# A change to a kernel

A Trainium2 kernel in raw Bass. Each change is traced through the code before it is run; then its result is given, and at the end why.

## The inputs

From the reference program:

~~~python
kernel_name = 'mk_adj_preln_d2_adj_512_a20f2c'
_drawn_inputs = setup_inputs
def setup_inputs(seed: int = 0):
    np.random.seed(seed)
    _w = jnp.asarray
    def _rec_inputs():
        import jax
        import jax.numpy as jnp
        _gk = jax.random.key(seed)
        x = -0.0002928 + 1 * jax.random.normal(jax.random.fold_in(_gk, 1), (4096, 512), jnp.float32)
        _a = jax.random.bernoulli(jax.random.fold_in(_gk, 2), 0.00390625, (4096, 4096))
        _a = jnp.logical_or(_a, jnp.swapaxes(_a, -1, -2))
        _a = jnp.logical_or(_a, jnp.eye(4096, dtype=bool))
        _af = _a.astype(jnp.float32)
        _af = _af * jax.random.uniform(jax.random.fold_in(_gk, 3), (4096, 4096), jnp.float32, 0.05, 1)
        adj = _af
        return x, adj
    x, adj = _rec_inputs()
    def _L0_gnn_setup():
        import jax, jax.numpy as jnp
        import numpy as np
        N = 8192
        D = 512
        key = jax.random.key(seed)
        k_h, k_a, k_q, k_k, k_v = jax.random.split(key, 5)
        H = jax.random.normal(k_h, (N, D), dtype=jnp.float32)
        A = jax.random.uniform(k_a, (N, N), dtype=jnp.float32)
        W_Q = jax.random.uniform(k_q, (D, D), dtype=jnp.float32)
        W_K = jax.random.uniform(k_k, (D, D), dtype=jnp.float32)
        W_V = jax.random.uniform(k_v, (D, D), dtype=jnp.float32)
        return {'H': H, 'A': A, 'W_Q': W_Q, 'W_K': W_K, 'W_V': W_V}
    _L0_gnn_all = _L0_gnn_setup()
    _L0_gnn_in = {k: v for k, v in _L0_gnn_all.items() if k in ('W_Q', 'W_K', 'W_V', )}
    del _L0_gnn_all
    def _L1_gnn_setup():
        import jax, jax.numpy as jnp
        import numpy as np
        N, DIN, F, H = (4096, 512, 64, 8)
        EPS = float(np.finfo(np.float64).eps)
        key = jax.random.key(seed)
        ks = jax.random.split(key, 6)
        scale_k = (6.0 / (DIN + F)) ** 0.5
        scale_a = (6.0 / (F + 1)) ** 0.5
        return {'x': jax.random.normal(ks[0], (N, DIN), jnp.float32), 'adj': jax.random.normal(ks[1], (N, N), jnp.float32), 'kernels': jax.random.uniform(ks[2], (H, DIN, F), jnp.float32, -scale_k, scale_k), 'attn_self': jax.random.uniform(ks[3], (H, F), jnp.float32, -scale_a, scale_a), 'attn_neigh': jax.random.uniform(ks[4], (H, F), jnp.float32, -scale_a, scale_a), 'biases': jnp.zeros((H, F), jnp.float32)}
    _L1_gnn_all = _L1_gnn_setup()
    _L1_gnn_in = {k: v for k, v in _L1_gnn_all.items() if k in ('kernels', 'attn_self', 'attn_neigh', 'biases', )}
    del _L1_gnn_all
    return {
        "x": x,
        "adj": adj,
        "L0_gnn_W_Q": _L0_gnn_in["W_Q"],
        "L0_gnn_W_K": _L0_gnn_in["W_K"],
        "L0_gnn_W_V": _L0_gnn_in["W_V"],
        "L1_gnn_kernels": _L1_gnn_in["kernels"],
        "L1_gnn_attn_self": _L1_gnn_in["attn_self"],
        "L1_gnn_attn_neigh": _L1_gnn_in["attn_neigh"],
        "L1_gnn_biases": _L1_gnn_in["biases"],
    }
def setup_inputs(seed=0):
    import zlib
    import numpy as np
    out = dict(_drawn_inputs(seed))
    spreads = {'L1_gnn_biases': (0.0, 0.8)}
    factors = {'L0_gnn_W_Q': 8.0,
     'L0_gnn_W_K': 7.871,
     'L1_gnn_kernels': 8.0,
     'L1_gnn_attn_self': 8.0,
     'L1_gnn_attn_neigh': 8.0}
    for name, (base, spread) in spreads.items():
        noise = np.random.default_rng([zlib.crc32(name.encode()), seed]).standard_normal(out[name].shape)
        drawn = base * np.exp(spread * noise) if base else spread * noise
        out[name] = jnp.asarray(drawn.astype(out[name].dtype))
    for name, factor in factors.items():
        out[name] = (out[name] * factor).astype(out[name].dtype)
    return out
~~~

## The kernel

This version passes the check below. Parts that the changes do not touch are left out, as marked.

~~~python
from contextlib import ExitStack
import numpy as np
import concourse.bass as bass
from concourse import mybir
ALU = mybir.AluOpType
ACT = mybir.ActivationFunctionType
AX = mybir.AxisListType
F32 = mybir.dt.float32
F16 = mybir.dt.float16
P = 128
N, D = 4096, 512
HEADS, F = 8, 64
BLOCKS = N // P
DT = D // P
CHUNK = 512
CHUNKS = N // CHUNK
TPC = CHUNK // P
LN_EPS = 1e-5
SUM_EPS = float(np.finfo(np.float64).eps)
P_SCALE = 2.0 ** 15
G_TOP = 1024.0
G_LEAST = 1e-30
# ... lines 23 to 29 stand in the diff
        self.number = 2 * pair + offset
        self.parity = offset % 2
        self.pair = pair + offset // 2
def ge(eng, sem, value):
    if isinstance(value, int) and value <= 0:
        return
    eng.wait_ge(sem, value)
def hold(eng, held):
    eng.sem_inc(held, 1)
def pipeline(eng, step, lag):
    def static(j):
        step(lambda k: RowBlock(j // 2, j % 2 - k) if 0 <= j - k < BLOCKS else None)
    for j in range(4):
        static(j)
    with eng.Fori(2, BLOCKS // 2) as pair:
        for offset in range(2):
            step(lambda k: RowBlock(pair, offset - k))
    for j in range(BLOCKS, BLOCKS + lag):
        static(j)
def open_allocator(nc, stack, prefix):
    def sb(name, shape, dt=F32):
        return stack.enter_context(nc.sbuf_tensor(prefix + name, shape, dt))
    def ps(name, shape=(P, CHUNK)):
        return stack.enter_context(nc.psum_tensor(prefix + name, list(shape), F32))
    def sem(name):
        return stack.enter_context(nc.semaphore(prefix + name))
# ... lines 56 to 67 left out
        sb, ps, sem = open_allocator(nc, stack, "m_")
# ... lines 69 to 92 left out
def project_rows(nc, kind, ident, rows, weights, res):
    query = kind == QUERY
    with ExitStack() as stack:
        sb, ps, sem = open_allocator(nc, stack, kind[0] + "_")
        xin = sb("xin", [P, 2, D])
        stats = sb("stats", [P, 6])
        mv = sb("mv", [P, 2])
        var = sb("var", [P, 1])
        std = sb("std", [P, 1])
        r0 = sb("r0", [P, 1])
        vrr = sb("vrr", [P, 1])
        corr = sb("corr", [P, 1])
        rstd = sb("rstd", [P, 2])
# ... lines 106 to 112 stand in the diff
        var_ready, std_ready = sem("var_ready"), sem("std_ready")
        norm_ready, h_ready = sem("norm_ready"), sem("h_ready")
        hT_ready, hT_copied, y_ready = sem("hT_ready"), sem("hT_copied"), sem("y_ready")
        stored = [sem("stored0"), sem("stored1")]
        if query:
            gtop = sb("gtop", [P, 1])
            gunit = sb("gunit", [P, 1])
            ginv = sb("ginv", [P, 1])
            gs = sb("gs", [P, D])
            gT = sb("gT", [P, 2, 2, D], F16)
            psG = ps("psG")
            g_step = sem("g_step")
            gs_ready, gT_ready = sem("gs_ready"), sem("gT_ready")
            gT_high, gT_low = sem("gT_high"), sem("gT_low")
            hT_high, hT_low = sem("hT_high"), sem("hT_low")
            h_high, h_low = sem("h_high"), sem("h_low")
        else:
            asn = sb("asn", [P, 2, D])
            fx = sb("fx", [P, 2, GROUPS, FX])
# ... lines 132 to 138 stand in the diff
        block = stack.enter_context(nc.Block())
        x_rows = rows.rearrange("(b p) d -> b p d", p=P)
        @block.sync
        def _(sp):
            if not query:
                sp.dma_start(weights, res["w_dram"].rearrange("(t p) n -> p t n", p=P)).then_inc(w_loaded, 16)
                for i, name in enumerate(("attn_self", "attn_neigh")):
                    sp.dma_start(asn[:, i, :], res[name].partition_broadcast(P)).then_inc(w_loaded, 16)
            def step(at):
                b = at(0)
                ge(sp, h_ready, b.number - 1)
                sp.dma_start(xin[:, b.parity, :], x_rows[b.number]).then_inc(x_loaded[b.parity], 16)
            pipeline(sp, step, 0)
# ... lines 152 to 161 stand in the diff
                        ge(act, h_low, b.number - 1)
# ... lines 163 to 240 stand in the diff
                pool.wait_ge(s, 16 * BLOCKS // 2)
            if not query:
                pool.wait_ge(sT_copied, 2)
                pool.dma_start(res["s_dram"].rearrange("(i q) m -> q i m", i=2), sT[:, :, :]).then_inc(s_stored, 16)
                pool.wait_ge(s_stored, 16)
# ... lines 246 to 324 stand in the diff
        wv = sb("wv", [P, DT, D])
        adj = sb("adj", [P, N])
        scores = sb("scores", [P, N])
        pT_hi = sb("pT_hi", [P, N], F16)
        pT_lo = sb("pT_lo", [P, N], F16)
        gT = sb("gT", [P, 2, 2, D], F16)
        row_scale = sb("row_scale", [P, 2])
        maxes = sb("maxes", [P, CHUNKS])
        neg_max = sb("neg_max", [P, 2])
        sums = sb("sums", [P, 2])
        recip = sb("recip", [P, 1])
# ... lines 336 to 340 left out
        psT = [ps("psT0"), ps("psT1")]
        psU, psV, psY = ps("psU"), ps("psV"), ps("psY")
        wv_loaded, x_loaded, x1_stored = sem("wv_loaded"), sem("x_loaded"), sem("x1_stored")
        adj_loaded = [sem(f"adj_loaded{q}") for q in range(CHUNKS // 2)]
# ... lines 345 to 349 left out
        u_ready, recip_ready, mean_ready = sem("u_ready"), sem("recip_ready"), sem("mean_ready")
        meanT_ready, meanT_copied = sem("meanT_ready"), sem("meanT_copied")
        y_ready, x1_ready = sem("y_ready"), sem("x1_ready")
        held, held_store = sem("held"), sem("held_store")
# ... lines 354 to 360 left out
            def step(at):
                b = at(0)
                ge(sp, scores_ready, CHUNKS * (b.number - 1))
                sp.dma_start(gT[:, b.parity, :, :], res["g_dram"][b.number]).then_inc(g_loaded[b.parity], 16)
                for q in range(CHUNKS // 2):
                    ge(sp, scores_taken, CHUNKS * (b.number - 1) + 2 * q + 2)
                    cols = slice(2 * q * CHUNK, (2 * q + 2) * CHUNK)
                    sp.dma_start(adj[:, cols], adj_rows[b.number, :, cols]).then_inc(adj_loaded[q], 16)
# ... lines 369 to 371 left out
            def step(at):
                a = at(2)
                if a:
                    ge(pool, x1_ready, a.number)
                    pool.wait_ge(mean_ready, a.number + 1)
                    hold(pool, held_store)
                    pool.dma_start(x_in[:, :], x_rows[a.number]).then_inc(x_loaded, 16)
                    pool.wait_ge(x1_ready, a.number + 1)
                    hold(pool, held_store)
                    pool.dma_start(x1_rows[a.number], x1_out[:, :]).then_inc(x1_stored, 16)
# ... lines 382 to 439 left out
            def step(at):
                b, a, z = at(0), at(1), at(2)
                for c in range(CHUNKS):
                    if a:
                        act.wait_ge(pT_ready, CHUNKS * a.number + c + 1)
                        act.activation(pT_hi[:, c * CHUNK:(c + 1) * CHUNK], psT[c % 2][:, :], ACT.Copy,
                                       scale=P_SCALE).then_inc(pT_high, 1)
                    if z and c == 1:
                        act.wait_ge(meanT_ready, z.number + 1)
                        act.activation(mean_hT[:, :], psV[:, :], ACT.Copy).then_inc(meanT_copied, 1)
                if b:
                    act.wait_ge(neg_ready, b.number + 1)
                    act.activation(scores[:, :], scores[:, :], ACT.Exp, bias=neg_max[:, b.parity:b.parity + 1],
                                   accum_out=sums[:, b.parity:b.parity + 1]).then_inc(exp_ready, 1)
            pipeline(act, step, 2)
        @block.vector
        def _(dve):
            def step(at):
# ... lines 458 to 460 left out
                    dve.tensor_copy(row_scale[:, b.parity:b.parity + 1], res["row_scale"][:, bass.ds(b.number, 1)]
                                    ).then_inc(scale_ready, 1)
                    dve.wait_ge(scale_ready, b.number + 1)
                for c in range(CHUNKS):
# ... lines 465 to 480 left out
                    if z and c == 3:
# ... lines 482 to 484 left out
                        dve.tensor_tensor(x1_out[:, :], psY[:, :], x_in[:, :], ALU.add).then_inc(x1_ready, 1)
                if b:
                    dve.wait_ge(scores_taken, CHUNKS * (b.number + 1))
                    dve.tensor_reduce(neg_max[:, b.parity:b.parity + 1], maxes[:, :], AX.X, ALU.max,
                                      negate=True).then_inc(neg_ready, 1)
                if a:
                    dve.wait_ge(exp_ready, a.number + 1)
                    dve.reciprocal(recip[:, :], sums[:, a.parity:a.parity + 1]).then_inc(recip_ready, 1)
                    dve.wait_ge(recip_ready, a.number + 1)
                    dve.wait_ge(u_ready, a.number + 1)
                    ge(dve, meanT_ready, a.number)
                    dve.tensor_scalar(mean_h[:, :], psU[:, :], recip[:, :], 1.0 / P_SCALE, ALU.mult, ALU.mult
# ... lines 497 to 503 stand in the diff
    ACT_HEADS = 2
    VEC_HEADS = GH - ACT_HEADS
    LEAD = 2
# ... lines 507 to 528 stand in the diff
        squared, pool_squared, exped, masked = sem("squared"), sem("pool_squared"), sem("exped"), sem("masked")
# ... lines 530 to 536 stand in the diff
        x1_view = res["x1_dram"].rearrange("(c t p) (g d) -> c g p t d", t=MT, p=P, g=GROUPS)
        y_view = res["out"].rearrange("(c t p) (g d) -> c g p t d", t=MT, p=P, g=GROUPS)
# ... lines 539 to 602 stand in the diff
                                   bias=fx[:, slot, GH * F + a:GH * F + a + 1]).then_inc(squared, 1)
                act.wait_ge(squared, ACT_HEADS * (g + 1))
                act.wait_ge(pool_squared, g + 1)
                act.activation(w[:, slot, :, :], w[:, slot, :, :], ACT.Exp, scale=-1.0).then_inc(exped, 1)
# ... lines 607 to 708 stand in the diff
                            pe.matmul(psO[pair][half][F * i:F * i + F, :], fx[:, slot, F * a:F * a + F],
                                      w[:, slot, a, half * CHUNK:(half + 1) * CHUNK],
                                      start=False, stop=False, skip_group_check=True)
                for half in range(HALVES):
                    for a in range(GH):
                        mm = pe.matmul(psR[half][32 * a:32 * a + 32, :], ones[:, :],
# ... lines 715 to 732 stand in the diff
    fx_dram = nc.dram_tensor("fx_dram", [BLOCKS, P, GROUPS, FX], F32).ap()
    s_dram = nc.dram_tensor("s_dram", [HEADS * BLOCKS, P], F32).ap()
    with nc.sbuf_tensor("ident", [P, P], F32) as ident:
        make_identity(nc, ident)
        with ExitStack() as stack:
            def resident(name, shape, dt):
                return stack.enter_context(nc.sbuf_tensor(name, shape, dt))
            res = {"x": x, "adj": adj, "w_v": wv, "g_dram": g_dram, "x1_dram": x1_dram,
# ... lines 741 to 744 left out
            with nc.sbuf_tensor("m_sb", [P, DT, D], F32) as m_sb, nc.semaphore("row_scale_ready") as ready:
# ... lines 746 to 749 left out
        with nc.sbuf_tensor("wk1_sb", [P, DT, D], F32) as wk1_sb:
# ... lines 751 to 774 left out
~~~

## The check

Each version is built for the chip and then run in the instruction-level simulator with its race detector on. The run must end, and the outputs must be finite and agree with the reference within bounds. A version can fail by a data race, a semaphore race, a deadlock, NaN or inf, wrong values, a read of memory that it has not written, or a refusal by the build. The simulator fills memory that was never written with NaN and refuses most reads of bytes that still belong to an earlier tile.

## Change 1, to the kernel above

~~~diff
--- before.py
+++ after.py
@@ -23,7 +23,7 @@
 GROUPS = 2
 GH = HEADS // GROUPS
 MC = 1024
-FX = GH * F + 2 * GH
+FX = GH * F + GH
 QUERY, GRAPH = "query", "graph"
 class RowBlock:
     def __init__(self, pair, offset):
@@ -106,7 +106,8 @@
         shift = sb("shift", [P, 2])
         h = sb("h", [P, 2, D])
         hT = sb("hT", [P, 2, D])
-        psT, psY = ps("psT"), ps("psY")
+        psT = [ps("psT0"), ps("psT1")]
+        psY = [ps("psY0"), ps("psY1")]
         x_loaded = [sem("x_loaded0"), sem("x_loaded1")]
         w_loaded = sem("w_loaded")
         dve_stat = sem("dve_stat")
@@ -132,7 +133,7 @@
             s_all = sb("s_all", [P, HEADS, BLOCKS])
             sT = sb("sT", [P, 2, P])
             prod = sb("prod", [P, 2, D])
-            feats_copied, prod_ready, sn_ready = sem("feats_copied"), sem("prod_ready"), sem("sn_ready")
+            feats_copied, prod_ready, s_ready = sem("feats_copied"), sem("prod_ready"), sem("s_ready")
             record_ready = sem("record_ready")
             sT_ready, sT_copied, s_stored = sem("sT_ready"), sem("sT_copied"), sem("s_stored")
         held, held_store = sem("held"), sem("held_store")
@@ -152,10 +153,23 @@
         @block.scalar
         def _(act):
             def step(at):
-                b, a = at(0), at(1)
+                b, a, z = at(0), at(1), at(2)
                 if b:
                     act.wait_ge(var_ready, b.number + 1)
                     act.activation(std[:, :], var[:, :], ACT.Sqrt).then_inc(std_ready, 1)
+                if a:
+                    act.wait_ge(hT_ready, a.number + 1)
+                    ge(act, y_ready, a.number - 1)
+                    if query:
+                        ge(act, hT_low, a.number - 1)
+                    act.activation(hT[:, a.parity, :], psT[a.parity][:, :], ACT.Copy).then_inc(hT_copied, 1)
+                if z and not query:
+                    act.wait_ge(y_ready, z.number + 1)
+                    ge(act, stored[z.parity], 16 * z.pair)
+                    act.activation(fx[:, z.parity, :, 0:GH * F],
+                                   psY[z.parity][:, :].rearrange("p (g f) -> p g f", g=GROUPS),
+                                   ACT.Copy).then_inc(feats_copied, 1)
+                if b:
                     act.wait_ge(norm_ready, b.number + 1)
                     ge(act, hT_ready, b.number - 1)
                     if query:
@@ -163,78 +177,69 @@
                     act.activation(h[:, b.parity, :], xin[:, b.parity, :], ACT.Relu,
                                    bias=shift[:, b.parity:b.parity + 1],
                                    scale=rstd[:, b.parity:b.parity + 1]).then_inc(h_ready, 1)
-                    act.wait_ge(hT_ready, b.number + 1)
-                    ge(act, y_ready, b.number - 1)
-                    if query:
-                        ge(act, hT_low, b.number - 1)
-                    act.activation(hT[:, b.parity, :], psT[:, :], ACT.Copy).then_inc(hT_copied, 1)
-                if a and query:
-                    act.wait_ge(gT_ready, a.number + 1)
-                    ge(act, stored[a.parity], 16 * a.pair)
-                    act.activation(gT[:, a.parity, 0, :], psG[:, :], ACT.Copy).then_inc(gT_high, 1)
-                if a and not query:
-                    act.wait_ge(y_ready, a.number + 1)
-                    ge(act, stored[a.parity], 16 * a.pair)
-                    act.activation(fx[:, a.parity, :, 0:GH * F], psY[:, :].rearrange("p (g f) -> p g f", g=GROUPS),
-                                   ACT.Copy).then_inc(feats_copied, 1)
-            pipeline(act, step, 1)
+                if z and query:
+                    act.wait_ge(gT_ready, z.number + 1)
+                    ge(act, stored[z.parity], 16 * z.pair)
+                    act.activation(gT[:, z.parity, 0, :], psG[:, :], ACT.Copy).then_inc(gT_high, 1)
+            pipeline(act, step, 2)
             if not query:
+                act.wait_ge(sT_ready, 2)
                 for half in range(2):
-                    act.wait_ge(sT_ready, 2)
-                    act.activation(sT[:, half, :], psT[:, half * P:(half + 1) * P], ACT.Copy).then_inc(sT_copied, 1)
+                    act.activation(sT[:, half, :], psT[0][:, half * P:(half + 1) * P], ACT.Copy).then_inc(sT_copied, 1)
         @block.tensor
         def _(pe):
             ge(pe, w_loaded, 0 if query else 48)
             def step(at):
-                b, a = at(0), at(1)
-                if b:
-                    pe.wait_ge(h_ready, b.number + 1)
-                    ge(pe, hT_copied, b.number)
+                a, z = at(1), at(2)
+                if a:
+                    pe.wait_ge(h_ready, a.number + 1)
+                    ge(pe, hT_copied, a.number - 1)
                     for t in range(DT):
-                        mm = pe.transpose(psT[:, t * P:(t + 1) * P], h[:, b.parity, t * P:(t + 1) * P], ident[:, :])
+                        mm = pe.transpose(psT[a.parity][:, t * P:(t + 1) * P], h[:, a.parity, t * P:(t + 1) * P],
+                                          ident[:, :])
                     mm.then_inc(hT_ready, 1)
-                if a and query:
-                    pe.wait_ge(gs_ready, a.number + 1)
-                    ge(pe, gT_low, a.number)
+                if z and query:
+                    pe.wait_ge(gs_ready, z.number + 1)
+                    ge(pe, gT_low, z.number)
                     for t in range(DT):
                         mm = pe.transpose(psG[:, t * P:(t + 1) * P], gs[:, t * P:(t + 1) * P], ident[:, :])
                     mm.then_inc(gT_ready, 1)
-                if b:
-                    pe.wait_ge(hT_copied, b.number + 1)
-                    ge(pe, gs_ready if query else feats_copied, b.number)
+                if a:
+                    pe.wait_ge(hT_copied, a.number + 1)
+                    ge(pe, gs_ready if query else feats_copied, a.number - 1)
                     for t in range(DT):
-                        mm = pe.matmul(psY[:, :], hT[:, b.parity, t * P:(t + 1) * P], weights[:, t, :],
+                        mm = pe.matmul(psY[a.parity][:, :], hT[:, a.parity, t * P:(t + 1) * P], weights[:, t, :],
                                        start=(t == 0), stop=(t == DT - 1))
                     mm.then_inc(y_ready, 1)
-            pipeline(pe, step, 1)
+            pipeline(pe, step, 2)
             if not query:
-                pe.wait_ge(sn_ready, 2 * BLOCKS)
+                pe.wait_ge(s_ready, BLOCKS)
                 pe.wait_ge(hT_copied, BLOCKS)
                 s_cols = s_all[:, :, :].rearrange("p h b -> p (h b)")
                 for half in range(2):
-                    pe.transpose(psT[:, half * P:(half + 1) * P], s_cols[:, half * P:(half + 1) * P],
+                    pe.transpose(psT[0][:, half * P:(half + 1) * P], s_cols[:, half * P:(half + 1) * P],
                                  ident[:, :]).then_inc(sT_ready, 1)
         @block.gpsimd
         def _(pool):
             def step(at):
-                b, a = at(0), at(1)
-                if b and query:
-                    pool.wait_ge(h_ready, b.number + 1)
-                    pool.tensor_copy(res["h_hi"][:, b.number, :], h[:, b.parity, :]).then_inc(h_high, 1)
-                    pool.wait_ge(h_high, b.number + 1)
-                    pool.tensor_tensor(res["h_lo"][:, b.number, :], h[:, b.parity, :],
-                                       res["h_hi"][:, b.number, :], ALU.subtract).then_inc(h_low, 1)
+                a, z = at(1), at(2)
                 if a and query:
-                    pool.wait_ge(gT_low, a.number + 1)
-                    pool.wait_ge(gT_high, a.number + 1)
+                    pool.wait_ge(h_ready, a.number + 1)
+                    pool.tensor_copy(res["h_hi"][:, a.number, :], h[:, a.parity, :]).then_inc(h_high, 1)
+                    pool.wait_ge(h_high, a.number + 1)
+                    pool.tensor_tensor(res["h_lo"][:, a.number, :], h[:, a.parity, :],
+                                       res["h_hi"][:, a.number, :], ALU.subtract).then_inc(h_low, 1)
+                if z and query:
+                    pool.wait_ge(gT_low, z.number + 1)
+                    pool.wait_ge(gT_high, z.number + 1)
                     hold(pool, held_store)
-                    pool.dma_start(res["g_dram"][a.number], gT[:, a.parity, :, :]).then_inc(stored[a.parity], 16)
-                if a and not query:
-                    pool.wait_ge(feats_copied, a.number + 1)
-                    pool.wait_ge(record_ready, a.number + 1)
+                    pool.dma_start(res["g_dram"][z.number], gT[:, z.parity, :, :]).then_inc(stored[z.parity], 16)
+                if z and not query:
+                    pool.wait_ge(feats_copied, z.number + 1)
+                    pool.wait_ge(record_ready, z.number + 1)
                     hold(pool, held_store)
-                    pool.dma_start(res["fx_dram"][a.number], fx[:, a.parity, :, :]).then_inc(stored[a.parity], 16)
-            pipeline(pool, step, 1)
+                    pool.dma_start(res["fx_dram"][z.number], fx[:, z.parity, :, :]).then_inc(stored[z.parity], 16)
+            pipeline(pool, step, 2)
             if query:
                 pool.wait_ge(h_low, BLOCKS)
             for s in stored:
@@ -246,79 +251,91 @@
         @block.vector
         def _(dve):
             SMALL = 6
-            def step(at):
-                b, a = at(0), at(1)
+            def variance(b):
+                n = b.number
+                dve.wait_ge(x_loaded[b.parity], 16 * (b.pair + 1))
+                dve.bn_stats(stats[:, :], xin[:, b.parity, :]).then_inc(dve_stat, 1)
+                dve.wait_ge(dve_stat, SMALL * n + 1)
+                hold(dve, held)
+                dve.bn_aggr(mv[:, :], stats[:, :]).then_inc(dve_stat, 1)
+                dve.wait_ge(dve_stat, SMALL * n + 2)
+                dve.tensor_scalar(var[:, :], mv[:, 1:2], LN_EPS, None, ALU.add).then_inc(var_ready, 1)
+            def norm(b):
+                n = b.number
+                dve.wait_ge(std_ready, n + 1)
+                dve.reciprocal(r0[:, :], std[:, :]).then_inc(dve_stat, 1)
+                dve.wait_ge(dve_stat, SMALL * n + 3)
+                dve.scalar_tensor_tensor(out=vrr[:, :], in0=r0[:, :], scalar=var[:, :], in1=r0[:, :],
+                                         op0=ALU.mult, op1=ALU.mult).then_inc(dve_stat, 1)
+                dve.wait_ge(dve_stat, SMALL * n + 4)
+                dve.tensor_scalar(corr[:, :], vrr[:, :], -0.5, 1.5, ALU.mult, ALU.add).then_inc(dve_stat, 1)
+                dve.wait_ge(dve_stat, SMALL * n + 5)
+                dve.tensor_tensor(rstd[:, b.parity:b.parity + 1], r0[:, :], corr[:, :], ALU.mult).then_inc(dve_stat, 1)
+                dve.wait_ge(dve_stat, SMALL * n + 6)
+                dve.scalar_tensor_tensor(out=shift[:, b.parity:b.parity + 1], in0=mv[:, 0:1], scalar=-1.0,
+                                         in1=rstd[:, b.parity:b.parity + 1],
+                                         op0=ALU.mult, op1=ALU.mult).then_inc(norm_ready, 1)
+            def scale_g(z):
+                n = z.number
+                dve.wait_ge(y_ready, n + 1)
+                ge(dve, gs_ready, n)
+                dve.tensor_reduce(gtop[:, :], psY[z.parity][:, :], AX.X, ALU.max,
+                                  apply_absolute_value=True).then_inc(g_step, 1)
+                dve.wait_ge(g_step, 3 * n + 1)
+                dve.tensor_scalar(gunit[:, :], gtop[:, :], G_LEAST, 1.0 / G_TOP, ALU.max, ALU.mult).then_inc(g_step, 1)
+                dve.wait_ge(g_step, 3 * n + 2)
+                dve.tensor_scalar(res["row_scale"][:, bass.ds(n, 1)], gunit[:, :], float(D) ** -0.5, None, ALU.mult)\
+                   .then_inc(res["row_scale_ready"], 1)
+                dve.reciprocal(ginv[:, :], gunit[:, :]).then_inc(g_step, 1)
+                dve.wait_ge(g_step, 3 * n + 3)
+                ge(dve, gT_ready, n)
+                dve.tensor_scalar(gs[:, :], psY[z.parity][:, :], ginv[:, :], None, ALU.mult).then_inc(gs_ready, 1)
+            def split_hT(a):
+                n = a.number
+                dve.wait_ge(hT_copied, n + 1)
+                src = hT[:, a.parity, :].rearrange("p (t q) -> p t q", t=DT)
+                dve.tensor_copy(res["hT_hi"][:, :, n, :], src).then_inc(hT_high, 1)
+                dve.wait_ge(hT_high, n + 1)
+                dve.tensor_tensor(res["hT_lo"][:, :, n, :], src, res["hT_hi"][:, :, n, :],
+                                  ALU.subtract).then_inc(hT_low, 1)
+            def split_g(z):
+                dve.wait_ge(gT_high, z.number + 1)
+                dve.tensor_tensor(gT[:, z.parity, 1, :], psG[:, :], gT[:, z.parity, 0, :],
+                                  ALU.subtract).then_inc(gT_low, 1)
+            def attention_terms(z):
+                n = z.number
+                if isinstance(n, int) and n == 0:
+                    dve.wait_ge(w_loaded, 48)
+                dve.wait_ge(feats_copied, n + 1)
+                ge(dve, s_ready, n)
+                ge(dve, record_ready, n)
+                for i in range(2):
+                    dve.tensor_tensor(prod[:, i, :].rearrange("p (g f) -> p g f", g=GROUPS),
+                                      fx[:, z.parity, :, 0:GH * F],
+                                      asn[:, i, :].rearrange("p (g f) -> p g f", g=GROUPS),
+                                      ALU.mult).then_inc(prod_ready, 1)
+                dve.wait_ge(prod_ready, 2 * n + 1)
+                dve.tensor_reduce(s_all[:, :, n], prod[:, 0, :].rearrange("p (h f) -> p h f", h=HEADS),
+                                  AX.X, ALU.add).then_inc(s_ready, 1)
+                dve.wait_ge(prod_ready, 2 * n + 2)
+                dve.tensor_reduce(fx[:, z.parity, :, GH * F:FX],
+                                  prod[:, 1, :].rearrange("p (g h f) -> p g h f", g=GROUPS, h=GH),
+                                  AX.X, ALU.add, negate=True).then_inc(record_ready, 1)
+            def step(at):
+                b, a, z = at(0), at(1), at(2)
                 if b:
-                    n = b.number
-                    dve.wait_ge(x_loaded[b.parity], 16 * (b.pair + 1))
-                    dve.bn_stats(stats[:, :], xin[:, b.parity, :]).then_inc(dve_stat, 1)
-                    dve.wait_ge(dve_stat, SMALL * n + 1)
-                    hold(dve, held)
-                    dve.bn_aggr(mv[:, :], stats[:, :]).then_inc(dve_stat, 1)
-                    dve.wait_ge(dve_stat, SMALL * n + 2)
-                    dve.tensor_scalar(var[:, :], mv[:, 1:2], LN_EPS, None, ALU.add).then_inc(var_ready, 1)
-                    dve.wait_ge(std_ready, n + 1)
-                    dve.reciprocal(r0[:, :], std[:, :]).then_inc(dve_stat, 1)
-                    dve.wait_ge(dve_stat, SMALL * n + 3)
-                    dve.scalar_tensor_tensor(out=vrr[:, :], in0=r0[:, :], scalar=var[:, :], in1=r0[:, :],
-                                             op0=ALU.mult, op1=ALU.mult).then_inc(dve_stat, 1)
-                    dve.wait_ge(dve_stat, SMALL * n + 4)
-                    dve.tensor_scalar(corr[:, :], vrr[:, :], -0.5, 1.5, ALU.mult, ALU.add).then_inc(dve_stat, 1)
-                    dve.wait_ge(dve_stat, SMALL * n + 5)
-                    dve.tensor_tensor(rstd[:, b.parity:b.parity + 1], r0[:, :], corr[:, :], ALU.mult).then_inc(dve_stat, 1)
-                    dve.wait_ge(dve_stat, SMALL * n + 6)
-                    dve.scalar_tensor_tensor(out=shift[:, b.parity:b.parity + 1], in0=mv[:, 0:1], scalar=-1.0,
-                                             in1=rstd[:, b.parity:b.parity + 1],
-                                             op0=ALU.mult, op1=ALU.mult).then_inc(norm_ready, 1)
+                    variance(b)
+                if z and query:
+                    scale_g(z)
+                if b:
+                    norm(b)
+                if z and not query:
+                    attention_terms(z)
                 if a and query:
-                    n = a.number
-                    dve.wait_ge(y_ready, n + 1)
-                    ge(dve, gs_ready, n)
-                    dve.tensor_reduce(gtop[:, :], psY[:, :], AX.X, ALU.max,
-                                      apply_absolute_value=True).then_inc(g_step, 1)
-                    dve.wait_ge(g_step, 3 * n + 1)
-                    dve.tensor_scalar(gunit[:, :], gtop[:, :], G_LEAST, 1.0 / G_TOP, ALU.max, ALU.mult).then_inc(g_step, 1)
-                    dve.wait_ge(g_step, 3 * n + 2)
-                    dve.tensor_scalar(res["row_scale"][:, bass.ds(n, 1)], gunit[:, :], float(D) ** -0.5, None, ALU.mult)\
-                       .then_inc(res["row_scale_ready"], 1)
-                    dve.reciprocal(ginv[:, :], gunit[:, :]).then_inc(g_step, 1)
-                    dve.wait_ge(g_step, 3 * n + 3)
-                    ge(dve, gT_ready, n)
-                    dve.tensor_scalar(gs[:, :], psY[:, :], ginv[:, :], None, ALU.mult).then_inc(gs_ready, 1)
-                if b and query:
-                    n = b.number
-                    dve.wait_ge(hT_copied, n + 1)
-                    src = hT[:, b.parity, :].rearrange("p (t q) -> p t q", t=DT)
-                    dve.tensor_copy(res["hT_hi"][:, :, n, :], src).then_inc(hT_high, 1)
-                    dve.wait_ge(hT_high, n + 1)
-                    dve.tensor_tensor(res["hT_lo"][:, :, n, :], src, res["hT_hi"][:, :, n, :],
-                                      ALU.subtract).then_inc(hT_low, 1)
-                if a and query:
-                    n = a.number
-                    dve.wait_ge(gT_high, n + 1)
-                    dve.tensor_tensor(gT[:, a.parity, 1, :], psG[:, :], gT[:, a.parity, 0, :],
-                                      ALU.subtract).then_inc(gT_low, 1)
-                if a and not query:
-                    n = a.number
-                    if isinstance(n, int) and n == 0:
-                        dve.wait_ge(w_loaded, 48)
-                    dve.wait_ge(feats_copied, n + 1)
-                    feats = fx[:, a.parity, :, 0:GH * F]
-                    for i in range(2):
-                        dve.tensor_tensor(prod[:, i, :].rearrange("p (g f) -> p g f", g=GROUPS), feats,
-                                          asn[:, i, :].rearrange("p (g f) -> p g f", g=GROUPS),
-                                          ALU.mult).then_inc(prod_ready, 1)
-                    dve.wait_ge(prod_ready, 2 * n + 1)
-                    dve.tensor_reduce(s_all[:, :, n], prod[:, 0, :].rearrange("p (h f) -> p h f", h=HEADS),
-                                      AX.X, ALU.add).then_inc(sn_ready, 1)
-                    dve.wait_ge(prod_ready, 2 * n + 2)
-                    dve.tensor_reduce(fx[:, a.parity, :, GH * F + GH:FX],
-                                      prod[:, 1, :].rearrange("p (g h f) -> p g h f", g=GROUPS, h=GH),
-                                      AX.X, ALU.add).then_inc(sn_ready, 1)
-                    dve.wait_ge(sn_ready, 2 * n + 2)
-                    dve.tensor_scalar(fx[:, a.parity, :, GH * F:GH * F + GH],
-                                      fx[:, a.parity, :, GH * F + GH:FX], -1.0, None, ALU.mult).then_inc(record_ready, 1)
-            pipeline(dve, step, 1)
+                    split_hT(a)
+                if z and query:
+                    split_g(z)
+            pipeline(dve, step, 2)
 def attend(nc, ident, res):
     with ExitStack() as stack:
         sb, ps, sem = open_allocator(nc, stack, "a_")
@@ -497,7 +514,8 @@
                                       ).then_inc(mean_ready, 1)
             pipeline(dve, step, 2)
 def aggregate(nc, ident, res):
-    KS = 4
+    KS = 8
+    AS = 4
     MT = MC // P
     HALVES = MC // CHUNK
     PAIRS = GH // 2
@@ -507,22 +525,22 @@
     FAR = 1e19
     with ExitStack() as stack:
         sb, ps, sem = open_allocator(nc, stack, "w_")
-        adjT = sb("adjT", [P, KS, MC])
-        far = sb("far", [P, MC])
+        far = sb("far", [P, AS, MC])
         fx = sb("fx", [P, KS, FX])
         s_rows = sb("s_rows", [P, 2, GH, MC])
         w = sb("w", [P, KS, GH, MC])
-        zeros = sb("zeros", [P, CHUNK], F16)
+        zeros = sb("zeros", [P, P], F16)
         ones = sb("ones", [P, 32])
         bias = sb("bias", [P, HEADS * F])
         outT = sb("outT", [P, PAIRS + 1, MC])
-        x1 = sb("x1", [P, MT, GH * F])
         y = sb("y", [P, MT, GH * F])
+        x1 = outT[:, 0:PAIRS, :].rearrange("p a m -> p (a m)").rearrange("p (t d) -> p t d", t=MT)
         recip = sb("recip", [P, MT, GH])
         psO = [[ps(f"psO{p}{half}") for half in range(HALVES)] for p in range(PAIRS)]
         psR = [ps(f"psR{half}") for half in range(HALVES)]
         psN = [ps("psN0"), ps("psN1")]
-        k_loaded = [sem(f"k_loaded{i}") for i in range(KS)]
+        adj_loaded = [sem(f"adj_loaded{i}") for i in range(AS)]
+        fx_loaded = [sem(f"fx_loaded{i}") for i in range(KS)]
         s_loaded, bias_loaded, x1_loaded = sem("s_loaded"), sem("bias_loaded"), sem("x1_loaded")
         const_ready = sem("const_ready")
         far_ready, diff_ready = sem("far_ready"), sem("diff_ready")
@@ -530,7 +548,7 @@
         w_used = sem("w_used")
         outT_copied, nat_ready, nat_taken = sem("outT_copied"), sem("nat_ready"), sem("nat_taken")
         eps_added, recip_ready, biased, y_ready = sem("eps_added"), sem("recip_ready"), sem("biased"), sem("y_ready")
-        y_stored = sem("y_stored")
+        y_stored, held = sem("y_stored"), sem("held")
         block = stack.enter_context(nc.Block())
         adjT_view = res["adjT"].rearrange("(b p) (c m) -> b c p m", p=P, m=MC)
         s_view = res["s_dram"].rearrange("(g h b) m -> g h (b m)", g=GROUPS, h=GH)
@@ -539,64 +557,54 @@
         BANKS = (PAIRS + 1) * HALVES
         PARTS = GROUPS * (N // MC)
         TURNS = BLOCKS // KS
-        def sweep(eng, step, first=None, middle=None, late=None):
-            def turn_of(o, c, group, turn):
+        def nothing(*_):
+            pass
+        def sweep(eng, step, tile=nothing, first=nothing, late=nothing, last=nothing):
+            def turn_of(o, c, group, turn, behind=nothing):
                 for slot in range(KS):
                     u = TURNS * o + turn
                     step(o, c, group, KS * turn + slot, slot, u, KS * u + slot)
+                    behind(slot)
             def part(c, group):
                 o = GROUPS * c + group
-                if first:
-                    first(o, c, group)
-                with eng.Fori(0, TURNS // 2) as turn:
+                first(o, c, group)
+                with eng.Fori(0, TURNS - 2) as turn:
                     turn_of(o, c, group, turn)
-                if middle:
-                    middle(o, c, group)
-                with eng.Fori(TURNS // 2, TURNS - 1) as turn:
-                    turn_of(o, c, group, turn)
-                if late:
-                    late(o, c, group)
+                before = not isinstance(o, int) or o > 0
+                turn_of(o, c, group, TURNS - 2, lambda t: tile(o - 1, t) if before else None)
+                if before:
+                    late(o - 1, c - 1 + group, 1 - group)
                 turn_of(o, c, group, TURNS - 1)
-            for group in range(GROUPS):
-                part(0, group)
-            with eng.Fori(1, N // MC) as c:
-                for group in range(GROUPS):
-                    part(c, group)
-        def exists(q):
-            return not isinstance(q, int) or q >= 0
+                if before:
+                    last(o - 1, c - 1 + group, 1 - group)
+            part(0, 0)
+            with eng.Fori(0, N // MC - 1) as c:
+                part(c, 1)
+                part(c + 1, 0)
+            part(N // MC - 1, 1)
         @block.sync
         def _(sp):
             sp.dma_start(bias[:, :], res["biases"].partition_broadcast(P)).then_inc(bias_loaded, 16)
-            def store_y(q, c, group):
-                sp.wait_ge(y_ready, q + 1)
-                sp.dma_start(y_view[c, group], y[:, :, :]).then_inc(y_stored, 16)
             def load_x1(q, c, group):
-                ge(sp, y_ready, q)
+                sp.wait_ge(nat_ready, MT * (q + 1))
                 sp.dma_start(x1[:, :, :], x1_view[c, group]).then_inc(x1_loaded, 16)
             def first(o, c, group):
-                if exists(o - 2):
+                if not (isinstance(o, int) and o < 2):
                     sp.wait_ge(w_used, KS + BLOCKS * (o - 1))
                 sp.dma_start(s_rows[:, group, :, :],
                              s_view[group, :, bass.ds(c * MC, MC)].partition_broadcast(P)).then_inc(s_loaded, 16)
             def step(o, c, group, k, slot, u, g):
+                sp.wait_ge(masked, g + 1)
+                sp.dma_start(far[:, slot % AS, :], adjT_view[k, c]).then_inc(adj_loaded[slot % AS], 16)
                 sp.wait_ge(w_used, g + 1)
-                sp.dma_start(adjT[:, slot, :], adjT_view[k, c]).then_inc(k_loaded[slot], 16)
-                sp.dma_start(fx[:, slot, :], res["fx_dram"][k, :, group, :]).then_inc(k_loaded[slot], 16)
-            def middle(o, c, group):
-                if exists(o - 2):
-                    store_y(o - 2, c - 1, group)
-                if exists(o - 1):
-                    load_x1(o - 1, c - 1 + group, 1 - group)
-            sweep(sp, step, first, middle)
-            store_y(PARTS - 2, N // MC - 1, 0)
+                sp.dma_start(fx[:, slot, :], res["fx_dram"][k, :, group, :]).then_inc(fx_loaded[slot], 16)
+            sweep(sp, step, first=first, late=load_x1)
             load_x1(PARTS - 1, N // MC - 1, 1)
-            store_y(PARTS - 1, N // MC - 1, 1)
-            sp.wait_ge(y_stored, 16 * PARTS)
         @block.scalar
         def _(act):
             def step(o, c, group, k, slot, u, g):
                 act.wait_ge(s_loaded, 16 * (o + 1))
-                act.wait_ge(k_loaded[slot], 32 * (u + 1))
+                act.wait_ge(fx_loaded[slot], 16 * (u + 1))
                 act.wait_ge(w_used, g + 1)
                 for a in range(ACT_HEADS):
                     act.activation(w[:, slot, a, :], s_rows[:, group, a, :], ACT.Square,
@@ -607,102 +615,108 @@
             sweep(act, step)
         @block.gpsimd
         def _(pool):
+            pool.sem_inc(w_used, KS)
+            pool.sem_inc(masked, AS)
+            pool.sem_inc(nat_taken, 2)
+            pool.sem_inc(y_stored, 16)
+            pool.sem_inc(y_ready, 1)
             pool.memset(zeros[:, :], 0.0).then_inc(const_ready, 1)
             pool.memset(ones[:, :], 1.0).then_inc(const_ready, 1)
-            pool.wait_ge(bias_loaded, 16)
             def step(o, c, group, k, slot, u, g):
                 pool.wait_ge(diff_ready, VEC_HEADS * (g + 1))
                 half = w[:, slot, ACT_HEADS:GH, :]
                 pool.tensor_tensor(half, half, half, ALU.mult).then_inc(pool_squared, 1)
-            def add_bias(q, group):
-                pool.wait_ge(nat_taken, MT * (q + 1))
-                columns = bias[:, group * GH * F:(group + 1) * GH * F]
-                pool.tensor_tensor(y[:, :, :], y[:, :, :], columns.unsqueeze(1).broadcast_to([P, MT, GH * F]),
-                                   ALU.add).then_inc(biased, 1)
-            def late(o, c, group):
-                if exists(o - 1):
-                    add_bias(o - 1, 1 - group)
-            sweep(pool, step, late=late)
-            add_bias(PARTS - 1, 1)
+            def store_y(q, c, group):
+                pool.wait_ge(y_ready, q + 2)
+                hold(pool, held)
+                pool.dma_start(y_view[c, group], y[:, :, :]).then_inc(y_stored, 16)
+            sweep(pool, step, last=store_y)
+            store_y(PARTS - 1, N // MC - 1, 1)
+            pool.wait_ge(y_stored, 16 * (PARTS + 1))
         @block.vector
         def _(dve):
             def differ(o, group, slot, u, g):
                 dve.wait_ge(s_loaded, 16 * (o + 1))
-                dve.wait_ge(k_loaded[slot], 32 * (u + 1))
-                ge(dve, diff_ready, VEC_HEADS * g)
-                dve.tensor_scalar(far[:, :], adjT[:, slot, :], 0.0, FAR, ALU.is_le, ALU.mult).then_inc(far_ready, 1)
+                dve.wait_ge(adj_loaded[slot % AS], 16 * (KS // AS * u + slot // AS + 1))
+                here = far[:, slot % AS, :]
+                dve.tensor_scalar(here, here, 0.0, FAR, ALU.is_le, ALU.mult).then_inc(far_ready, 1)
+                dve.wait_ge(fx_loaded[slot], 16 * (u + 1))
                 dve.wait_ge(w_used, g + 1)
                 dve.wait_ge(far_ready, g + 1)
                 for a in range(ACT_HEADS, GH):
                     dve.scalar_tensor_tensor(out=w[:, slot, a, :], in0=s_rows[:, group, a, :],
-                                             scalar=fx[:, slot, GH * F + a:GH * F + a + 1], in1=far[:, :],
+                                             scalar=fx[:, slot, GH * F + a:GH * F + a + 1], in1=here,
                                              op0=ALU.add, op1=ALU.add).then_inc(diff_ready, 1)
             def mask(slot, g):
                 dve.wait_ge(exped, g + 1)
                 dve.scalar_tensor_tensor(out=w[:, slot, 0:ACT_HEADS, :],
-                                         in0=adjT[:, slot, :].unsqueeze(1).broadcast_to([P, ACT_HEADS, MC]), scalar=0.0,
-                                         in1=w[:, slot, 0:ACT_HEADS, :], op0=ALU.is_gt, op1=ALU.mult).then_inc(masked, 1)
+                                         in0=far[:, slot % AS, :].unsqueeze(1).broadcast_to([P, ACT_HEADS, MC]),
+                                         scalar=0.0, in1=w[:, slot, 0:ACT_HEADS, :],
+                                         op0=ALU.is_equal, op1=ALU.mult).then_inc(masked, 1)
             def step(o, c, group, k, slot, u, g):
+                ahead = (slot + LEAD) % KS, u + (slot + LEAD) // KS, g + LEAD
                 if not (isinstance(k, int) and k + LEAD >= BLOCKS):
-                    ahead = slot + LEAD
-                    differ(o, group, ahead % KS, u + ahead // KS, g + LEAD)
+                    differ(o, group, *ahead)
+                elif not (isinstance(o, int) and o == PARTS - 1):
+                    differ(o + 1, 1 - group, *ahead)
                 mask(slot, g)
             def copy_out(q):
                 dve.wait_ge(w_used, KS + BLOCKS * (q + 1))
-                ge(dve, nat_ready, MT * q)
+                dve.wait_ge(y_ready, q + 1)
                 for i, banks in enumerate(psO + [psR]):
                     for half in range(HALVES):
                         dve.tensor_copy(outT[:, i, half * CHUNK:(half + 1) * CHUNK], banks[half][:, :]
                                         ).then_inc(outT_copied, 1)
-            def normalise(q):
-                ge(dve, y_stored, 16 * q)
-                for t in range(MT):
-                    nat = psN[t % 2]
-                    n = MT * q + t
-                    dve.wait_ge(nat_ready, n + 1)
-                    sums = nat[:, PAIRS * P:(PAIRS + 1) * P].rearrange("p (a r) -> p a r", a=GH)[:, :, 0]
-                    dve.tensor_scalar(recip[:, t, :], sums, SUM_EPS, None, ALU.add).then_inc(eps_added, 1)
-                    dve.wait_ge(eps_added, n + 1)
-                    dve.reciprocal(recip[:, t, :], recip[:, t, :]).then_inc(recip_ready, 1)
-                    dve.wait_ge(recip_ready, n + 1)
-                    dve.tensor_tensor(y[:, t, :].rearrange("p (a f) -> p a f", a=GH),
-                                      nat[:, 0:PAIRS * P].rearrange("p (a f) -> p a f", a=GH),
-                                      recip[:, t, :].unsqueeze(2).broadcast_to([P, GH, F]), ALU.mult
-                                      ).then_inc(nat_taken, 1)
-            def add_x1(q):
+            def normalise(q, t):
+                if t == 0:
+                    dve.wait_ge(y_stored, 16 * (q + 1))
+                nat = psN[t % 2]
+                n = MT * q + t
+                dve.wait_ge(nat_ready, n + 1)
+                sums = nat[:, PAIRS * P:(PAIRS + 1) * P].rearrange("p (a r) -> p a r", a=GH)[:, :, 0]
+                dve.tensor_scalar(recip[:, t, :], sums, SUM_EPS, None, ALU.add).then_inc(eps_added, 1)
+                dve.wait_ge(eps_added, n + 1)
+                dve.reciprocal(recip[:, t, :], recip[:, t, :]).then_inc(recip_ready, 1)
+                dve.wait_ge(recip_ready, n + 1)
+                dve.tensor_tensor(y[:, t, :].rearrange("p (a f) -> p a f", a=GH),
+                                  nat[:, 0:PAIRS * P].rearrange("p (a f) -> p a f", a=GH),
+                                  recip[:, t, :].unsqueeze(2).broadcast_to([P, GH, F]), ALU.mult
+                                  ).then_inc(nat_taken, 1)
+            def add_x1(q, c, group):
+                dve.wait_ge(nat_taken, 2 + MT * (q + 1))
+                columns = bias[:, group * GH * F:(group + 1) * GH * F]
+                dve.tensor_tensor(y[:, :, :], y[:, :, :], columns.unsqueeze(1).broadcast_to([P, MT, GH * F]),
+                                  ALU.add).then_inc(biased, 1)
                 dve.wait_ge(biased, q + 1)
                 dve.wait_ge(x1_loaded, 16 * (q + 1))
                 dve.scalar_tensor_tensor(out=y[:, :, :], in0=y[:, :, :], scalar=0.0, in1=x1[:, :, :],
                                          op0=ALU.max, op1=ALU.add).then_inc(y_ready, 1)
             def first(o, c, group):
-                for slot in range(LEAD):
-                    differ(o, group, slot, TURNS * o, BLOCKS * o + slot)
-                if exists(o - 1):
+                if isinstance(o, int) and o == 0:
+                    for slot in range(LEAD):
+                        differ(o, group, slot, 0, slot)
+                else:
                     copy_out(o - 1)
-                if exists(o - 2):
-                    add_x1(o - 2)
-            def middle(o, c, group):
-                if exists(o - 1):
-                    normalise(o - 1)
-            sweep(dve, step, first, middle)
+            dve.wait_ge(bias_loaded, 16)
+            sweep(dve, step, tile=normalise, first=first, late=add_x1)
             copy_out(PARTS - 1)
-            add_x1(PARTS - 2)
-            normalise(PARTS - 1)
-            add_x1(PARTS - 1)
+            for t in range(MT):
+                normalise(PARTS - 1, t)
+            add_x1(PARTS - 1, N // MC - 1, 1)
         @block.tensor
         def _(pe):
-            pe.sem_inc(w_used, KS)
             pe.wait_ge(const_ready, 2)
             def first(o, c, group):
                 ge(pe, outT_copied, BANKS * o)
                 for bank in psO[0] + psO[1] + psR:
-                    pe.matmul(bank[:, :], zeros[:, 0:P], zeros[:, :], start=True, stop=False, skip_group_check=True)
+                    pe.matmul(bank[:, :].rearrange("p (i q) -> p i q", q=P), zeros[:, :],
+                              zeros[:, :].unsqueeze(1).broadcast_to([P, CHUNK // P, P]), start=True, stop=False, skip_group_check=True)
             def step(o, c, group, k, slot, u, g):
                 for pair in reversed(range(PAIRS)):
                     if pair:
                         pe.wait_ge(exped, g + 1)
                     else:
-                        pe.wait_ge(masked, g + 1)
+                        pe.wait_ge(masked, AS + g + 1)
                     for half in range(HALVES):
                         for i in range(2):
                             a = 2 * pair + i
@@ -715,18 +729,16 @@
                                        w[:, slot, a, half * CHUNK:(half + 1) * CHUNK],
                                        start=False, stop=False, skip_group_check=True)
                 mm.then_inc(w_used, 1)
-            def turn_back(q):
-                pe.wait_ge(outT_copied, BANKS * (q + 1))
-                for t in range(MT):
-                    ge(pe, nat_taken, MT * q + t - 1)
-                    for i in range(PAIRS + 1):
-                        mm = pe.transpose(psN[t % 2][:, i * P:(i + 1) * P], outT[:, i, t * P:(t + 1) * P], ident[:, :])
-                    mm.then_inc(nat_ready, 1)
-            def middle(o, c, group):
-                if exists(o - 1):
-                    turn_back(o - 1)
-            sweep(pe, step, first, middle)
-            turn_back(PARTS - 1)
+            def turn_back(q, t):
+                if t == 0:
+                    pe.wait_ge(outT_copied, BANKS * (q + 1))
+                pe.wait_ge(nat_taken, MT * q + t + 1)
+                for i in range(PAIRS + 1):
+                    mm = pe.transpose(psN[t % 2][:, i * P:(i + 1) * P], outT[:, i, t * P:(t + 1) * P], ident[:, :])
+                mm.then_inc(nat_ready, 1)
+            sweep(pe, step, tile=turn_back, first=first)
+            for t in range(MT):
+                turn_back(PARTS - 1, t)
 def program(nc, x, adj, adjT, wqT, wkT, wv, wk1, attn_self, attn_neigh, biases, out):
     g_dram = nc.dram_tensor("g_dram", [BLOCKS, P, 2, D], F16).ap()
     x1_dram = nc.dram_tensor("x1_dram", [N, D], F32).ap()
~~~

### Trace

1. The hunks, in order.
 - `FX = GH * F + GH`: record width drops from 264 to 260.
 - `project_rows` allocations: `psT` and `psY` become two banks each; `sn_ready` becomes `s_ready`.
 - `project_rows` engines: the pipeline gets lag 2 on scalar, tensor, gpsimd and vector. The vector code is split into functions, and one negated reduce writes the record.
 - `aggregate` constants and buffers: `KS` 4 to 8, new `AS = 4`. `adjT` is gone and `far` is `[P, AS, MC]`. `fx` and `w` double, `zeros` shrinks, and `x1` becomes a view of `outT`.
 - `aggregate` semaphores: `k_loaded` splits into `adj_loaded` and `fx_loaded`; `held` is added.
 - `sweep`: hooks are now `tile`, `first`, `late`, `last`, and the parts are regrouped.
 - Sync: `load_x1` becomes the `late` hook, and y stores leave this queue.
 - Gpsimd: preloads five semaphores and stores y.
 - Vector: differs in place in `far`, looks ahead into the next part, normalises per tile, adds bias.
 - Tensor: zeroing matmul with a broadcast operand; `turn_back` per tile.

2. PSUM in `project_rows`. Is a bank rewritten early? The transpose of block a waits `ge(pe, hT_copied, a.number - 1)`, the copy of a-2, which had the same parity. The matmul into `psY[a.parity]` waits `gs_ready` or `feats_copied` at a-1, the last reader of a-2. For a=5 both ask for 4, meaning blocks 0 to 3. Query uses five banks of eight. Closed.

3. Rows in `project_rows`. `hT[:, a.parity]` is rewritten after `y_ready` a-1 and `hT_low` a-1. `h[:, b.parity]` is rewritten after `hT_ready` b-1 and, for query, `h_low` b-1. `fx` and `gT` wait for `stored[z.parity]` at 16*z.pair: z=4 asks 32, the stores of 0 and 2. `prod` is guarded by `ge(dve, s_ready, n)` and `ge(dve, record_ready, n)`.

4. `mv` in `project_rows`: `norm(b)` reads it last in `shift`, and `variance(b+1)` rewrites it. At b=0 nothing waits `norm_ready` on vector. The rewrite comes after `dve.wait_ge(dve_stat, SMALL * n + 1)`, the completion of a `bn_stats` issued after `shift` on the strict FIFO queue that the Trainium skill (PSUM page) gives for VectorE. That rests on queue order behind the waited completion, with no semaphore on the read itself, so a small doubt stays.

5. Do the engines of `project_rows` cycle? Vector at step b needs y of b-2 for `scale_g`; tensor issues that at its step b-1 after `gs_ready` b-2, given by vector at step b-1. Scalar's `hT` copy of b-2 at its step b-1 needs only h of b-2, from its own step b-2. No cycle.

6. The record: `tensor_reduce(... ALU.add, negate=True)` fills 4 columns per group, GH*F to FX. Readers use `GH * F + a` with a below 4, the negated value as before. `fx_dram` is `[BLOCKS, P, GROUPS, FX]`, so it follows. Closed.

7. Space in `aggregate`, bytes per partition: `far` 16384, `fx` 8*260*4 = 8320, `s_rows` 32768, `w` 131072, `zeros` 256, `ones` 128, `bias` 2048, `outT` 12288, `y` 8192, `recip` 128, `ident` 512. The sum is 212096. The Trainium skill (SBUF page) gives about 208 KiB usable, about 212,800. It fits by about 700 bytes if nothing else is resident; the call site of `aggregate` is left out.

8. Preloads. Can a wait on `masked` be met by different increments? Vector's first increment of `masked` follows `exped`, which follows `pool_squared`, which gpsimd issues after its `sem_inc` lines. Tensor's first `w_used` follows `const_ready`, after the preload. Ordered. `pool.sem_inc(y_stored, 16)` precedes DMAs that use that semaphore; the Trainium skill (DMA page) says a DMA semaphore must be 0 at first use, so this remains a doubt, met only at the first y store.

9. Ring counts in `aggregate`. Sync loads `far[:, slot % AS, :]` after `masked` g+1, that is AS + (g-4) + 1, the mask of g-4. Vector waits `adj_loaded[slot % AS]` at 16*(2u + slot//4 + 1). For g=12, u=1 and slot=4: 16*4 = 64, the fourth load of ring slot 0 (g = 0, 4, 8, 12). Correct. `fx_loaded` at 16*(u+1) is correct too. Part 0 runs without `tile` and `late`. At its end vector calls `differ(o + 1, ...)`, which needs `s_loaded` 32; sync gives it in `first(1)` after its k=31 loads, which need only mask 27 and use 23. No cycle there.

10. Part 1, o=1, turn 2. Sync's order from `sweep` is: eight steps of turn 2 (k=16 to 23, g=48 to 55), then `late`, then `turn_of(o, c, group, TURNS - 1)` with k=24 to 31. Its `late` is `load_x1(0, ...)`, which starts with `sp.wait_ge(nat_ready, MT * (q + 1))`, that is 8. Question: can all eight `turn_back` calls happen before sync loads k=24?

11. Tensor calls `turn_back(0, t)` behind slot t of turn 2, so `nat_ready` reaches 8 only after its step of k=23, g=55. Each step waits `pe.wait_ge(masked, AS + g + 1)`: 59 for g=54 and 60 for g=55. Before that it needs vector's masks of k=22 and k=23.

12. Vector at k=22 (slot 6, u=6, g=54) first forms `ahead` = (0, 7, 56). `k + LEAD` is 24, below 32, so `differ(o, group, *ahead)` runs before `mask(slot, g)`. It waits `adj_loaded[0]` at 16*(2*7 + 0 + 1) = 240, the fifteenth load of ring slot 0. Loads g = 0, 4, ..., 52 are fourteen, 224. The fifteenth is g=56, k=24, which sync issues only after `load_x1`.

13. Is there another producer of `adj_loaded[0]`, or a preload of `nat_ready`? Gpsimd preloads `w_used`, `masked`, `nat_taken`, `y_stored` and `y_ready` only. `nat_ready` grows only by `mm.then_inc(nat_ready, 1)` in `turn_back`, and `adj_loaded` only in sync's step. So sync waits for `nat_ready` 8; tensor stops at k=22 with `nat_ready` at 6; vector stops in the differ of k=24; that load sits behind sync's wait. The cycle closes on every schedule.

14. Remaining places. `turn_back` waits `nat_taken` MT*q + t + 1 with preload 2: the tile two back, correct. `x1` lies over `outT[:, 0:PAIRS, :]`, loaded after all transposes and released to `copy_out` by `y_ready` q+1: correct in order. The zeroing matmul writes 4*128 = 512 columns of a bank with F16 zeros: sound. `store_y` waits `y_ready` q+2 with preload 1: correct.

15. Weighing. The certain fault is the four-way wait in part 1, turn 2: sync's `load_x1` stands before the loads that vector needs two steps ahead. The `mv` rewrite, the preloaded `y_stored` and the tight space are only possible faults. The `y_stored` one would be reached later than the stall unless a check objects at once. The forecast is a deadlock.

Verdict before the run: it deadlocks (chance of passing: 3 in 100).

### Result

The version deadlocked.

~~~text
DeadlockException: Deadlock detected!
simulate(): machine quiescent with 42 timeline(s) still parked — deadlock:
  core 0 I-10699: parked on SemWait { wait: SyncWait { sync_type: semaphore, id: 202, ant_name: Some("w_nat_ready"), wait_mode: sem_ge_reg, wait_value: None, wait_reg: Some("SP_tmp_4253") }, receive_overhead_ns: 0 }
  core 0 I-10773: parked on SemWait { wait: SyncWait { sync_type: semaphore, id: 182, ant_name: Some("w_fx_loaded0"), wait_mode: sem_ge_reg, wait_value: None, wait_reg: Some("Activation_tmp_5421") }, receive_overhead_ns: 4 }
  core 0 I-6333: parked on SemWait { wait: SyncWait { sync_type: semaphore, id: 195, ant_name: Some("w_diff_ready"), wait_mode: sem_ge_reg, wait_value: None, wait_reg: Some("Pool_tmp_6330") }, receive_overhead_ns: 35 }
  core 0 I-7304: parked on SemWait { wait: SyncWait { sync_type: semaphore, id: 178, ant_name: Some("w_adj_loaded0"), wait_mode: sem_ge_reg, wait_value: None, wait_reg: Some("DVE_tmp_7301") }, receive_overhead_ns: 7 }
  core 0 I-9225: parked on SemWait { wait: SyncWait { sync_type: semaphore, id: 199, ant_name: Some("w_masked"), wait_mode: sem_ge_reg, wait_value: None, wait_reg: Some("PE_tmp_9222") }, receive_overhead_ns: 29 }
[cut]
~~~

## Trying a fix

Steps 10 to 13 found it: SP parks on `w_nat_ready`, DVE on `w_adj_loaded0`, PE on `w_masked`; Pool and Activation trail. The k=24 to 31 loads must precede `load_x1`. Loads from k=28 need masks behind `add_x1`, so both hooks move to `last`.

~~~diff
--- before.py
+++ after.py
@@ -599,5 +599,5 @@
                 sp.wait_ge(w_used, g + 1)
                 sp.dma_start(fx[:, slot, :], res["fx_dram"][k, :, group, :]).then_inc(fx_loaded[slot], 16)
-            sweep(sp, step, first=first, late=load_x1)
+            sweep(sp, step, first=first, last=load_x1)
             load_x1(PARTS - 1, N // MC - 1, 1)
         @block.scalar
@@ -699,5 +699,5 @@
                     copy_out(o - 1)
             dve.wait_ge(bias_loaded, 16)
-            sweep(dve, step, tile=normalise, first=first, late=add_x1)
+            sweep(dve, step, tile=normalise, first=first, last=add_x1)
             copy_out(PARTS - 1)
             for t in range(MT):
~~~

Sync now issues k=24 to 31 before waiting for `nat_ready`, and vector finishes those masks before needing x1. The load still precedes `first(o+1)`, whose rows vector needs at k=30, but its wait ends with turn 2. `add_x1` still precedes `copy_out`, and `store_y` already stands last. No count or space changes. A hidden race around the preloads or the x1 view remains the chief risk. Chance of passing: 85 in 100.

The patched version stopped with an error in the simulator.

~~~text
RuntimeError: Attempt to update semaphore #208 w_y_stored in software dma but it must start at 0 and instead its value is 16
~~~

### A second try, on top of the first

The first fault no longer shows; one that it hid does. The message names `w_y_stored`, value 16, in a software DMA that must find its semaphore at 0. That 16 is `pool.sem_inc(y_stored, 16)`, a line change 1 added before the gpsimd store; steps 8 and 15 kept it as a doubt. The Trainium skill (DMA: Bandwidth & Descriptors) gives the same rule. One repair is to drop the preload and take 16 off both waits that count it. Vector's reuse of `y` for part q needs the q stores before it, 16*q, and gpsimd's last wait needs 16*PARTS. The other preloaded semaphores, `w_used`, `masked`, `nat_taken` and `y_ready`, are raised by engine instructions only, so they stay.

~~~diff
--- before.py
+++ after.py
@@ -619,5 +619,4 @@
             pool.sem_inc(masked, AS)
             pool.sem_inc(nat_taken, 2)
-            pool.sem_inc(y_stored, 16)
             pool.sem_inc(y_ready, 1)
             pool.memset(zeros[:, :], 0.0).then_inc(const_ready, 1)
@@ -633,5 +632,5 @@
             sweep(pool, step, last=store_y)
             store_y(PARTS - 1, N // MC - 1, 1)
-            pool.wait_ge(y_stored, 16 * (PARTS + 1))
+            pool.wait_ge(y_stored, 16 * PARTS)
         @block.vector
         def _(dve):
@@ -670,5 +669,5 @@
             def normalise(q, t):
                 if t == 0:
-                    dve.wait_ge(y_stored, 16 * (q + 1))
+                    ge(dve, y_stored, 16 * q)
                 nat = psN[t % 2]
                 n = MT * q + t
~~~

The first store finds 0, and each later store follows a `normalise` that waited for all stores before it, so every count is exact and two stores never overlap. The new risk is q = 0: in the loop the value 16*q sits in a register, so `ge` emits a wait for 0, which should be met at once. Its later increments are ordered behind it through `y_ready`. Wrong values after the first store remain a smaller risk. Chance of passing: 84 in 100.

The patched version passed the check.

The run confirms both patches together, a wait for 0 included; neither hunk of the first was tested alone, and the patched version was not run on a chip. It cures both faults. It gives up `add_x1` before the masks of k=24 to 31: load and add now follow the part, as the store already did. False in the first try: "The k=24 to 31 loads must precede `load_x1`"; only k=24 and 25 must, and `late` on sync comes before both.

## Why change 1 failed

The rule is in the code: a `wait_ge` whose producer needs work queued behind that wait never ends. Vector reads `LEAD` = 2 blocks ahead, so the loads of k=24 and 25 may not stand behind a wait for the eighth `turn_back`. Before the change `x1` had its own buffer, and `load_x1` waited only for `ge(sp, y_ready, q)`, the add of an earlier part. The view of `outT` brought in the wait for all eight `turn_back` calls.

The second rule is the one that the simulator enforced: a semaphore that a software DMA raises must stand at 0 at its first use, so a wait on it cannot be eased by a preload. Before the change `ge(dve, y_stored, 16 * q)` counted stores alone, and sync issued them.

A chip would hang on the first fault too, since the engines meet the same waits.

The trace in hindsight. The forecast was right, and steps 10 to 13 decided it. Step 5 is false in "needs only h of b-2": the `hT` copy also waits for `y_ready` and, for query, `hT_low`, both at the count b-3. Step 15 is false in "four-way wait": the cycle has three engines, sync, tensor and vector.

The build settles the space doubt of step 7, which rested on a left-out call site. The `y_stored` doubt of step 8 was a second fault, hidden behind the stall as step 15 foresaw. The patched version keeps the `mv` rewrite of step 4 and passed with the race detector on, which clears it for the simulator; nothing here settles it for a chip.

To carry over. When a wait is placed on a load queue inside a software pipeline, list the loads queued behind it, and check that the awaited increments need none of them, counting how far ahead the consumer (here `LEAD`) reads. Before preloading a semaphore, check that no software DMA raises it.
